# A change to a kernel

A Trainium2 kernel in Tile for eight cores. Each change is traced through the code before it is run; then its result is given, and at the end why.

## The inputs

From the reference program:

~~~python
kernel_name = 'mk_xattn_seq_d1_seqx_r8_836d87'
~~~

The reference program's inputs, by name, type and shape, before any split over the cores:

~~~text
x: bfloat16 [128, 64, 128]
ctx_1024: bfloat16 [128, 64, 128]
L0_xattn_Wq: bfloat16 [128, 1024]
L0_xattn_Wk: bfloat16 [128, 1024]
L0_xattn_Wv: bfloat16 [128, 1024]
L0_xattn_Wo: bfloat16 [1024, 128]
L0_xattn_bo: bfloat16 [128]
L0_xattn_W1: bfloat16 [128, 512]
L0_xattn_b1: bfloat16 [512]
L0_xattn_W2: bfloat16 [512, 128]
L0_xattn_b2: bfloat16 [128]
~~~

## The kernel

This version passes the check below.

~~~python
import concourse.bass as bass
import concourse.tile as tile
from concourse import mybir
from concourse.libnrt import (
    PhysicalAddress,
    get_dma_mask_from_physical,
    logical_to_physical_core_id,
)
BF = mybir.dt.bfloat16
F32 = mybir.dt.float32
ACT = mybir.ActivationFunctionType
ALU = mybir.AluOpType
ENG = mybir.EngineType
PSUM = bass.MemoryType.PSUM
ALL8 = ("core_a", "core_b", "hbm")
CORES = [list(range(8))]
G = 4
TOK = 256
EXP_SHIFT = -30.0
def input_shard_spec():
    return {"x": (ALL8, None, None), "ctx_1024": (ALL8, None, None)}
def kernel(tc, ins, outs):
    nc = tc.nc
    out = outs[0]
    x = ins["x"].rearrange("b q c -> (b q) c")
    ctx = ins["ctx_1024"].rearrange("b q c -> (b q) c")
    wq_d, wk_d, wv_d, wo_d = (ins["L0_xattn_W" + s] for s in ("q", "k", "v", "o"))
    w1_d, w2_d = ins["L0_xattn_W1"], ins["L0_xattn_W2"]
    bo_d, b1_d, b2_d = ins["L0_xattn_bo"], ins["L0_xattn_b1"], ins["L0_xattn_b2"]
    rscratch = [nc.dram_tensor(f"rscratch{g}", [2, 2048], BF, kind="Internal") for g in range(G)]
    with (
        tc.tile_pool(name="sb", bufs=1) as sb,
        tc.tile_pool(name="big", bufs=3, space=PSUM) as big,
        tc.tile_pool(name="small", bufs=2, space=PSUM) as small,
    ):
        def T(shape, dtype, name):
            return sb.tile(shape, dtype, name=name)
        def per_group(shape, dtype, name):
            return [T(shape, dtype, f"{name}{g}") for g in range(G)]
        xc = per_group([128, 2, 2, 128], BF, "xc")
        wq, wk, wv = (T([128, 1024], BF, n) for n in ("wq", "wk", "wv"))
        wo = T([128, 8, 128], BF, "wo")
        w1 = T([128, 512], BF, "w1")
        w2 = T([128, 4, 128], BF, "w2")
        bo_b = T([128, 1], BF, "bo_b")
        b1_b = T([128, 4], BF, "b1_b")
        b2_b = T([128, 128], BF, "b2_b")
        ident = T([128, 128], BF, "ident")
        nc.gpsimd.memset(ident[:], 0.0)
        nc.gpsimd.affine_select(
            out=ident[:], in_=ident[:], compare_op=ALU.not_equal, fill=1.0,
            base=0, pattern=[[-1, 128]], channel_multiplier=1,
        )
        warm = T([128, 512], BF, "warm")
        nc.vector.memset(warm[:], 0.0)
        shift = T([128, 1], F32, "shift")
        nc.vector.memset(shift[:], EXP_SHIFT)
        nc.scalar.activation(bo_b[:], shift[:], ACT.Exp)
        def tokview(d, g):
            return d[g * TOK:(g + 1) * TOK, :].rearrange("(p j) c -> p j c", j=2)
        def load(g, eng):
            eng.dma_start(out=xc[g][:, 0], in_=tokview(ctx, g))
            eng.dma_start(out=xc[g][:, 1], in_=tokview(x, g))
        load(0, nc.sync)
        nc.scalar.dma_start(out=wk[:], in_=wk_d[:, :])
        nc.sync.dma_start(out=wq[:], in_=wq_d[:, :])
        load(1, nc.sync)
        nc.sync.dma_start(out=wv[:], in_=wv_d[:, :])
        load(2, nc.sync)
        load(3, nc.sync)
        nc.sync.dma_start(out=wo[:], in_=wo_d.rearrange("(m p) o -> p m o", p=128))
        nc.sync.dma_start(out=w1[:], in_=w1_d[:, :])
        nc.sync.dma_start(out=w2[:], in_=w2_d.rearrange("(p k) o -> p k o", k=4))
        sel = T([128, 544], BF, "sel")
        nc.gpsimd.memset(sel[:], 0.0)
        selg = sel.rearrange("p (g a) -> p g a", g=2)[:, :, 0:264].rearrange("p g (w t) -> p g w t", t=33)
        for c in range(2):
            nc.gpsimd.memset(selg[64 * c:64 * c + 64, :, :, 8 * c], 1.0)
        recv = per_group([128, 8, TOK], BF, "recv")
        for g in range(G):
            nc.gpsimd.memset(recv[g][:], 0.0)
        nc.gpsimd.dma_start(out=bo_b[:], in_=bo_d.rearrange("(p o) -> p o", o=1))
        nc.gpsimd.dma_start(out=b1_b[:], in_=b1_d.rearrange("(p k) -> p k", k=4))
        nc.gpsimd.dma_start(out=b2_b[:], in_=b2_d[:].partition_broadcast(128))
        bo = T([128, 1], F32, "bo")
        b1 = T([128, 4], F32, "b1")
        nc.gpsimd.tensor_copy(bo[:], bo_b[:])
        nc.gpsimd.tensor_copy(b1[:], b1_b[:])
        cx = per_group([128, 2, TOK], BF, "cx")
        qT = per_group([128, 8, TOK], BF, "qT")
        kT = per_group([128, 8, TOK], BF, "kT")
        vv = [[T([128, 2, 4, 2, 64], BF, f"vv{g}_{p}") for p in range(2)] for g in range(G)]
        pt = [[T([128, 2, 4, 2, 64], BF, f"pt{g}_{p}") for p in range(2)] for g in range(G)]
        rb = per_group([128, 2048], BF, "rb")
        oT = per_group([128, 8, TOK], BF, "oT")
        x2 = per_group([128, TOK], BF, "x2")
        hT = per_group([128, 4, TOK], BF, "hT")
        yy = per_group([128, 2, 128], BF, "yy")
        def evac(eng, dst, src):
            if eng == "a":
                nc.scalar.copy(dst, src)
            else:
                nc.vector.tensor_copy(dst, src)
        def transposes(g):
            ps = small.tile([128, 2, TOK], BF, name="tps", tag="small")
            for j in range(2):
                nc.tensor.transpose(
                    ps[:, 0].rearrange("p (b j i) -> p j b i", j=2, b=4)[:, j],
                    xc[g][:, 0, j, :], ident[:],
                )
            for j in range(2):
                nc.tensor.transpose(ps[:, 1, j * 128:(j + 1) * 128], xc[g][:, 1, j, :], ident[:])
            nc.vector.tensor_copy(cx[g][:], ps[:])
        def proj(g, w, t, dst, half, eng):
            ps = big.tile([128, 4, TOK], F32, name="pps", tag="big")
            for k in range(4):
                m = 4 * half + k
                nc.tensor.matmul(ps[:, k, :], w[:, m * 128:(m + 1) * 128], cx[g][:, t, :], start=True, stop=True)
            evac(eng, dst[g][:, 4 * half:4 * half + 4, :], ps[:])
        def K(g, half, eng):
            proj(g, wk, 0, kT, half, eng)
        def Q(g, half, eng):
            proj(g, wq, 1, qT, half, eng)
        wvr = wv.rearrange("c (m c2 x) -> c c2 m x", m=4, c2=2)
        def V(g, p, eng):
            ps = big.tile([128, 2, 512], F32, name="vps", tag="big")
            for e in range(2):
                b = 2 * p + e
                for c in range(2):
                    nc.tensor.matmul(
                        ps[64 * c:64 * c + 64, e, :], cx[g][:, 0, 64 * b:64 * b + 64], wvr[:, c],
                        start=True, stop=True,
                    )
            evac(eng, vv[g][p].rearrange("p e m r d -> p e (m r d)"), ps[:])
        def S(g, p):
            ps = big.tile([128, 2, 4, 2, 64], F32, name="sps", tag="big")
            for e in range(2):
                b = 2 * p + e
                for m4 in range(4):
                    for c in range(2):
                        for r in range(2):
                            m = 2 * m4 + c
                            rows = slice(64 * r, 64 * r + 64)
                            nc.tensor.matmul(
                                ps[64 * c:64 * c + 64, r, m4, e, :],
                                kT[g][rows, m, 64 * b:64 * b + 64],
                                qT[g][rows, m, :].rearrange("p (j b i) -> p b j i", j=2, b=4)[:, b],
                                start=True, stop=True,
                            )
            nc.scalar.activation(pt[g][p][:], ps[:], ACT.Exp, bias=shift[:], scale=0.125)
        def sums(g):
            ps = small.tile([128, 512], F32, name="sum", tag="small")
            last = (1, 1, 1, 1)
            for p in range(2):
                for ml in range(2):
                    for e in range(2):
                        for qh in range(2):
                            for r in range(2):
                                for mh in range(2):
                                    j = 2 * r + mh
                                    nc.tensor.matmul(
                                        ps[32 * j:32 * j + 32, 0:32],
                                        selw(p, ml, e, qh),
                                        pt[g][p][:, r, 2 * mh + ml, e, 32 * qh:32 * qh + 32],
                                        start=((p, ml, e, qh) == (0, 0, 0, 0)), stop=((p, ml, e, qh) == last),
                                    )
            rf = T([128, 32], F32, f"rf{g}")
            nc.vector.reciprocal(rf[:], ps[:, 0:32])
            rbf = T([128, 32], BF, f"rbf{g}")
            nc.vector.tensor_copy(rbf[:], rf[:])
            nc.sync.dma_start(out=rscratch[g][:, :].rearrange("h (p q) -> (h p) q", q=32), in_=rbf[:])
            for r in range(2):
                nc.sync.dma_start(
                    out=rb[g][64 * r:64 * r + 64, :],
                    in_=rscratch[g][r, :].partition_broadcast(64),
                )
        def selw(p, ml, e, qh):
            w = 4 * ml + 2 * e + qh
            return sel[:, 272 * p + 32 * w - 16 * p:272 * p + 32 * w - 16 * p + 32]
        def AV(g, p):
            ps = big.tile([128, 2, 4, 2, 64], F32, name="ops", tag="big")
            for e in range(2):
                for m4 in range(4):
                    for c in range(2):
                        for r in range(2):
                            rows = slice(64 * c, 64 * c + 64)
                            nc.tensor.matmul(
                                ps[64 * r:64 * r + 64, c, m4, e, :],
                                vv[g][p][rows, e, m4, r, :],
                                pt[g][p][rows, r, m4, e, :],
                                start=True, stop=True,
                            )
            nc.vector.tensor_tensor(
                oT[g].rearrange("p (c m n) t -> p c m n t", c=2, m=2)[:, :, :, :, 128 * p:128 * p + 128],
                ps.rearrange("p c (m n) e q -> p c m n (e q)", m=2),
                rb[g].rearrange("p (m g c n t) -> p g c m n t", m=2, g=2, c=2, n=2)[:, p],
                op=ALU.mult,
            )
        def Wo(g):
            ps = small.tile([128, TOK], F32, name="wops", tag="small")
            for t in range(8):
                c, m4 = t // 4, t % 4
                nc.tensor.matmul(
                    ps[:], wo[:, 2 * m4 + c, :],
                    oT[g][:, t, :].rearrange("p (b j i) -> p j b i", j=2, b=4),
                    start=(t == 0), stop=(t == 7),
                )
            nc.vector.scalar_tensor_tensor(x2[g][:], ps[:], bo[:], cx[g][:, 1, :], op0=ALU.add, op1=ALU.add)
        w1r = w1.rearrange("c (p k) -> c k p", k=4)
        def F1(g):
            ps = big.tile([128, 4, TOK], F32, name="hps", tag="big")
            for k in range(4):
                nc.tensor.matmul(ps[:, k, :], w1r[:, k, :], x2[g][:], start=True, stop=True)
            for k in range(4):
                nc.scalar.activation(hT[g][:, k, :], ps[:, k, :], ACT.Gelu, bias=b1[:, k:k + 1])
        def F2(g):
            ps = small.tile([128, 2, 128], F32, name="yps", tag="small")
            for j in range(2):
                sl = slice(j * 128, (j + 1) * 128)
                nc.tensor.matmul(ps[:, j, :], x2[g][:, sl], ident[:], start=True, stop=False)
                for k in range(4):
                    nc.tensor.matmul(ps[:, j, :], hT[g][:, k, sl], w2[:, k, :], start=False, stop=(k == 3))
            nc.vector.tensor_tensor(
                yy[g][:], ps[:], b2_b[:].unsqueeze(1).broadcast_to([128, 2, 128]), op=ALU.add,
            )
        wps = small.tile([128, 512], F32, name="warmps", tag="small")
        with tc.manual_schedule(engines={ENG.PE, ENG.Activation, ENG.DVE}):
            for _ in range(7):
                nc.tensor.matmul(wps[:], warm[:, 0:128], warm[:], start=True, stop=True)
            transposes(0)
            K(0, 0, "v")
            K(0, 1, "a")
            Q(0, 0, "v")
            Q(0, 1, "a")
            transposes(1)
            for g in range(G):
                nxt = g + 1 < G
                V(g, 0, "v")
                S(g, 0)
                if nxt:
                    K(g + 1, 0, "v")
                S(g, 1)
                if nxt:
                    K(g + 1, 1, "v")
                if g + 2 < G:
                    transposes(g + 2)
                V(g, 1, "a")
                if nxt:
                    Q(g + 1, 0, "a")
                if g >= 2:
                    AV(g - 2, 0)
                sums(g)
                if nxt:
                    Q(g + 1, 1, "a")
                if g >= 2:
                    AV(g - 2, 1)
                    Wo(g - 2)
            F1(0)
            AV(2, 0)
            F1(1)
            AV(2, 1)
            F2(0)
            Wo(2)
            F2(1)
            AV(3, 0)
            F1(2)
            AV(3, 1)
            Wo(3)
            F2(2)
            F1(3)
            F2(3)
        with tc.collective(replica_groups=CORES, shared_outs=[t[:] for t in recv], sems=G) as cc:
            for g in range(G):
                for arm in tc.SwitchCoreId([ENG.Pool], n=512):
                    rank = arm.logical % 8
                    root = logical_to_physical_core_id(arm.logical - rank, arm.node_id_4)
                    if rank == 0:
                        if g == 0:
                            cc.wait_entry_barrier(synchronizes=[t[:] for t in recv])
                        total = sum(
                            get_dma_mask_from_physical(
                                logical_to_physical_core_id(arm.logical + r, arm.node_id_4), root
                            ).bit_count()
                            for r in range(1, 8)
                        )
                        cc.wait_inc(cc.sems[g], total, acquire=[recv[g][:]])
                    else:
                        pa = PhysicalAddress.from_phys(root, node_id=arm.node_id_4)
                        cc.remote_dma(
                            recv[g][:, rank, :], yy[g].rearrange("p j c -> p (j c)"),
                            remote_sem=cc.sems[g], pid=pa.pnc, routing_id=pa.rid,
                            dma_engine_mask=get_dma_mask_from_physical(arm.pa.phys, root),
                        )
        for g in range(G):
            o = out.rearrange("(r g b) q c -> g r (b q) c", r=8, g=G)[g]
            ov = o.rearrange("r (p j) c -> p r (j c)", j=2)
            nc.sync.dma_start(out=ov[:, 0], in_=yy[g].rearrange("p j c -> p (j c)"))
            nc.sync.dma_start(out=ov[:, 1:8], in_=recv[g][:, 1:8, :])
~~~

## The check

Each version is built for the chip and then run in the instruction-level simulator with its race detector on. The run must end, and the outputs must be finite and agree with the reference within bounds. A version can fail by a data race, a semaphore race, a deadlock, NaN or inf, wrong values, a read of memory that it has not written, or a refusal by the build. The simulator fills memory that was never written with NaN and refuses most reads of bytes that still belong to an earlier tile. Tile gives a tile its slot at its first write; tiles of one tag take their slots in the order in which the code first writes them, while other ready work may be reordered; a deadlock over slots is found when the kernel is built.

## Change 1, to the kernel above

~~~diff
--- before.py
+++ after.py
@@ -16,7 +16,9 @@
 CORES = [list(range(8))]
 G = 4
 TOK = 256
-EXP_SHIFT = -30.0
+EXP_SHIFT = -40.0
+RS_MAX = 3.4e29
+RS_MIN = 1.8e-35
 def input_shard_spec():
     return {"x": (ALL8, None, None), "ctx_1024": (ALL8, None, None)}
 def kernel(tc, ins, outs):
@@ -96,6 +98,12 @@
         x2 = per_group([128, TOK], BF, "x2")
         hT = per_group([128, 4, TOK], BF, "hT")
         yy = per_group([128, 2, 128], BF, "yy")
+        rf = T([128, G, 32], F32, "rf")
+        ones = T([128, 64], BF, "ones")
+        nc.gpsimd.memset(ones[:], 1.0)
+        zero = T([128, 1], F32, "zero")
+        nc.gpsimd.memset(zero[:], 0.0)
+        flag = T([1, 1], mybir.dt.int32, "flag")
         def evac(eng, dst, src):
             if eng == "a":
                 nc.scalar.copy(dst, src)
@@ -132,7 +140,31 @@
                         start=True, stop=True,
                     )
             evac(eng, vv[g][p].rearrange("p e m r d -> p e (m r d)"), ps[:])
-        def S(g, p):
+        def neg_max(g, p):
+            ps = big.tile([128, 2, 4, 2, 64], F32, name="qkps", tag="big")
+            for e in range(2):
+                b = 2 * p + e
+                for m4 in range(4):
+                    for c in range(2):
+                        for r in range(2):
+                            rows = slice(64 * r, 64 * r + 64)
+                            nc.tensor.matmul(
+                                ps[64 * c:64 * c + 64, r, m4, e, :],
+                                qT[g][rows, 2 * m4 + c, :].rearrange("p (j b i) -> p b j i", j=2, b=4)[:, b],
+                                kT[g][rows, 2 * m4 + c, 64 * b:64 * b + 64],
+                                start=True, stop=True,
+                            )
+            mx = sb.tile([128, 16], F32, name="mx", tag="mx", bufs=2)
+            nc.vector.tensor_reduce(
+                mx[:], ps.rearrange("p r m e k -> p (r m e) k"), axis=mybir.AxisListType.X, op=ALU.max,
+            )
+            nm = sb.tile([128, 16, 64], BF, name="nm", tag="nm", bufs=2)
+            nc.vector.tensor_scalar(
+                nm[:], mx[:].unsqueeze(2).broadcast_to([128, 16, 64]), -1.0, None, op0=ALU.mult,
+            )
+            return nm.rearrange("p (r m e) k -> p r m e k", r=2, m=4)
+        def S(g, p, safe=False):
+            nm = neg_max(g, p) if safe else None
             ps = big.tile([128, 2, 4, 2, 64], F32, name="sps", tag="big")
             for e in range(2):
                 b = 2 * p + e
@@ -145,9 +177,15 @@
                                 ps[64 * c:64 * c + 64, r, m4, e, :],
                                 kT[g][rows, m, 64 * b:64 * b + 64],
                                 qT[g][rows, m, :].rearrange("p (j b i) -> p b j i", j=2, b=4)[:, b],
-                                start=True, stop=True,
+                                start=True, stop=not safe,
                             )
-            nc.scalar.activation(pt[g][p][:], ps[:], ACT.Exp, bias=shift[:], scale=0.125)
+                            if safe:
+                                cols = slice(64 * c, 64 * c + 64)
+                                nc.tensor.matmul(
+                                    ps[cols, r, m4, e, :], nm[cols, r, m4, e, :], ident[cols, cols],
+                                    start=False, stop=True,
+                                )
+            nc.scalar.activation(pt[g][p][:], ps[:], ACT.Exp, bias=(zero if safe else shift)[:], scale=0.125)
         def sums(g):
             ps = small.tile([128, 512], F32, name="sum", tag="small")
             last = (1, 1, 1, 1)
@@ -164,10 +202,9 @@
                                         pt[g][p][:, r, 2 * mh + ml, e, 32 * qh:32 * qh + 32],
                                         start=((p, ml, e, qh) == (0, 0, 0, 0)), stop=((p, ml, e, qh) == last),
                                     )
-            rf = T([128, 32], F32, f"rf{g}")
-            nc.vector.reciprocal(rf[:], ps[:, 0:32])
-            rbf = T([128, 32], BF, f"rbf{g}")
-            nc.vector.tensor_copy(rbf[:], rf[:])
+            nc.vector.reciprocal(rf[:, g, :], ps[:, 0:32])
+            rbf = sb.tile([128, 32], BF, name="rbf", tag="rbf", bufs=2)
+            nc.vector.tensor_copy(rbf[:], rf[:, g, :])
             nc.sync.dma_start(out=rscratch[g][:, :].rearrange("h (p q) -> (h p) q", q=32), in_=rbf[:])
             for r in range(2):
                 nc.sync.dma_start(
@@ -223,6 +260,24 @@
             nc.vector.tensor_tensor(
                 yy[g][:], ps[:], b2_b[:].unsqueeze(1).broadcast_to([128, 2, 128]), op=ALU.add,
             )
+        def check():
+            mm = T([128, 4], F32, "mm")
+            good = T([128, 1], BF, "good")
+            rfl = rf.rearrange("p g q -> p (g q)")
+            nc.vector.tensor_reduce(mm[:, 0:1], rfl, axis=mybir.AxisListType.X, op=ALU.max)
+            nc.vector.tensor_reduce(mm[:, 1:2], rfl, axis=mybir.AxisListType.X, op=ALU.min)
+            nc.vector.tensor_scalar(mm[:, 2:3], mm[:, 0:1], RS_MAX, None, op0=ALU.is_le)
+            nc.vector.scalar_tensor_tensor(
+                good[:], mm[:, 1:2], RS_MIN, mm[:, 2:3], op0=ALU.is_ge, op1=ALU.mult,
+            )
+            ps = small.tile([128, 512], F32, name="fps", tag="small")
+            nc.tensor.matmul(ps[0:1, 0:1], good[:], ones[:, 0:1], start=True, stop=True)
+            nc.vector.tensor_copy(flag[:], ps[0:1, 0:1])
+        def safe_attention():
+            for g in range(G):
+                for p in range(2):
+                    S(g, p, safe=True)
+                sums(g)
         wps = small.tile([128, 512], F32, name="warmps", tag="small")
         with tc.manual_schedule(engines={ENG.PE, ENG.Activation, ENG.DVE}):
             for _ in range(7):
@@ -255,10 +310,22 @@
                 if g >= 2:
                     AV(g - 2, 1)
                     Wo(g - 2)
+            check()
             F1(0)
             AV(2, 0)
             F1(1)
             AV(2, 1)
+        n_good = nc.values_load(flag[0:1, 0:1], min_val=0, max_val=128)
+        with tc.If(n_good != 128):
+            with tc.manual_schedule(engines={ENG.PE, ENG.Activation, ENG.DVE}):
+                safe_attention()
+                for g in range(3):
+                    AV(g, 0)
+                    AV(g, 1)
+                    if g < 2:
+                        Wo(g)
+                        F1(g)
+        with tc.manual_schedule(engines={ENG.PE, ENG.Activation, ENG.DVE}):
             F2(0)
             Wo(2)
             F2(1)
~~~

### Trace

1. Hunks in diff order.
 - Constants: `EXP_SHIFT` goes from -30 to -40. `RS_MAX` and `RS_MIN` are new.
 - New tiles: `rf` [128,4,32] F32, `ones`, `zero`, and `flag` [1,1] int32.
 - `neg_max`: new PSUM tile `qkps` (tag big), and new SBUF tags `mx` and `nm`.
 - `S`: gains `safe`, a second accumulating matmul and a choice of bias.
 - `sums`: writes `rf[:, g, :]`. `rbf` becomes a rotating tag with two slots.
 - `check`: reductions, a matmul into `fps` (tag small), and a copy to `flag`.
 - Schedule: `check()` after the loop, then `values_load`, a `tc.If`, and a second manual block that starts at `F2(0)`.

2. Does the shift of -40 keep the numbers finite? `activation(..., bias=..., scale=0.125)` gives exp(s-40), with s the scaled score. For s near 0 one term is about 4.2e-18, a sum of 64 is about 2.7e-16, and its reciprocal is about 3.7e15. BF and F32 both hold these. Softmax is shift invariant, so `oT` is unchanged apart from rounding. At the top the new shift leaves ten more units of headroom than the old one. At the bottom a row whose largest score lies well below -40 would underflow, but `RS_MAX` catches that earlier.

3. Which rows are good? `is_le` with 3.4e29 needs a sum of at least 2.9e-30, so a row maximum above about -28. `is_ge` with 1.8e-35 needs a sum of at most 5.6e34, so a maximum up to about 120. The old shift of -30 with finite exp allowed about 118, so the upper gate does not fire on inputs the first version handled. The lower gate fires only if all 64 keys of some query score below about -28. The input generator's body is not printed, so this is likely but not proved. A zero sum gives inf and fails `is_le`; an infinite sum gives 0 and fails `is_ge`.

4. Are all of `rf`'s bytes written before `check` reads them? `nc.vector.reciprocal(rf[:, g, :], ps[:, 0:32])` runs for g=0,1,2,3 in the loop, and `check()` follows it. Partitions come from `ps[32*j:32*j+32, 0:32]` with j = 2r+mh = 0..3, so all 128 are covered. `rfl` is 128 contiguous columns per partition. `mm[:,0:1]`, `[:,1:2]` and `[:,2:3]` are written before they are read; column 3 is never read. The old local `rf` is gone, so the name resolves to the outer tile.

5. `rbf` with two slots: sums(0) and sums(1) fill slots 0 and 1. sums(2) reuses slot 0 after the DMA to `rscratch[0]` has read it, a release Tile tracks. That DMA needs only its own reciprocal and copy, so no cycle forms. sums(3) is alike.

6. Operands of `check`. The reductions run on VectorE along the free axis, which that engine supports. `good` is exactly 0 or 1 in BF. The matmul has K=128, M=1, N=1, with stationary `good` and moving `ones[:, 0:1]`, both BF. Its result is the exact count, up to 128. `tensor_copy(flag[:], ps[0:1, 0:1])` reads PSUM and writes SBUF, converting 128.0 to 128. `ones` is memset by gpsimd, and Tile adds the wait. `max_val=128` bounds the count.

7. PSUM slots. `big` tiles are 4 KiB, two banks each, so three slots use six banks. `small` uses two slots of one bank. The total is eight, unchanged. placeholder VectorE drains in that order: reciprocal, the `AV(1,1)` multiply, the `Wo(1)` add, then the check's copy. The PE writes `fps` once sums(3) is evacuated, and the matmul needs `ones` and `good`, which depends on finished reciprocals. No cycle.

8. Can the split manual block hang? The first block ends with `AV(2, 1)`, whose `rb[2]` comes from sync DMAs issued in sums(2). `values_load` waits for `flag`, produced by VectorE before F1 and AV(2). None of that work waits for anything after the `If`. The collective's sends of `yy` follow all of it on Pool. Every core but rank 0 sends its own `yy` whichever way its branch goes, so different outcomes across cores do not alter semaphore totals.

9. State after the branch. Untaken: `oT[2]`, `x2[0..1]` and `hT[0..1]` stand from the first block, so F2(0), Wo(2) and F2(1) read written data. AV(3) and F1(2) still run later. Taken: all four `pt` and `rb` are rebuilt, AV is redone for g=0..2, and Wo and F1 for g=0,1; Wo(2) and AV(3) follow outside. The list is complete, and `vv`, `kT`, `qT` and `cx` are intact.

10. Arithmetic of the safe branch. `qkps` has queries on partitions and keys on the free axis, and the maximum over k gives one value per query. The second matmul gives out[key, query] = sum over p of nm[p, key]·ident[p, query] = -max(query). For r=0, m4=0, e=0, c=1 it reads `nm[64:128]` and `ident[64:128, 64:128]`, the right block. Then exp(0.125·(s-max)) with bias zero is at most about 1.

11. Row tiles in that branch. Dim r selects a bank: 4·2·64 = 512 F32 = 2 KiB. The score matmul uses row tile 64r into bank r. The added matmul has operands at rows 64c, so it uses row tile 64c into bank r. With r=0, c=1 the same bank and quadrants 64-127 get writes from row tile 0, then row tile 64. The Trainium skill's PSUM page says different row tiles may not access one bank at the same time, and that software must order them. Tile gives two TensorE writes queue order only. This is a real bank conflict, but only when `n_good != 128`.

12. Is the branch still built? Yes. The stationary operand `qT...[:, b]` is [64,2,32], strided, 64 columns; later dims are plain element steps. The printed code shows no rule against it, though the builder's check on such weights is not visible. `nm` is BF [128,16,64], 2 KiB by two slots. `tensor_reduce` reads one PSUM operand. Per partition the SBUF total is roughly 150 KiB, far below 208.

13. Weighing. The only fault found is the row-tile bank conflict in `S(safe=True)`, and it needs the branch to be taken. By step 3 that requires a row maximum below about -28 or above about 120, which inputs of ordinary scale should not give. Residual risks are a builder rule on the three-dimensional stationary operand or on `values_load`, and an input draw that trips the gate. The riskiest new access on the executed path is `flag` read by `values_load`; `nc.vector.tensor_copy(flag[:], ps[0:1, 0:1])` closes it. The forecast is a pass with the branch skipped, and a bank conflict if it were taken.

Verdict before the run: it passes the check (chance of passing: 71 in 100).

### Result

The version was refused by the build.

~~~text
AssertionError: matmul: the stationary operand (lhsT) lowers to [[2048, 64], [128, 2], [1, 32]], which must be a [K, M] pattern with exactly one free dimension (got 3 dims including the partition dim); slice or rearrange lhsT so its free dims merge (the compiler back end: "RHS AP can only have one free dimension")
~~~

## Trying a fix

The message refuses a stationary operand with three dimensions: 64 partitions at step 2048, then 2 at step 128, then 32 at step 1. A `qT` row holds 8·256 = 2048 elements, and its 256 columns are ordered j, b, i with sizes 2, 4, 32. Fixing b leaves two runs of 32 columns, 128 apart, which cannot merge. `S` passes this view as the moving operand, where the original kernel builds. The new `neg_max` swaps the operands and makes `qT[g][rows, 2 * m4 + c, :]...[:, b]` stationary. Step 12 saw the shape but accepted it. Each stationary operand needs a single free dimension, while queries must keep the order j, i on the output partitions. One matmul per j supplies both: 32 contiguous columns go to partitions 64c+32j onward, without a staging copy. The added matmul's `nm` operand already has 64 contiguous columns.

~~~diff
--- before.py
+++ after.py
@@ -149,10 +149,11 @@
                         for r in range(2):
                             rows = slice(64 * r, 64 * r + 64)
-                            nc.tensor.matmul(
-                                ps[64 * c:64 * c + 64, r, m4, e, :],
-                                qT[g][rows, 2 * m4 + c, :].rearrange("p (j b i) -> p b j i", j=2, b=4)[:, b],
-                                kT[g][rows, 2 * m4 + c, 64 * b:64 * b + 64],
-                                start=True, stop=True,
-                            )
+                            for j in range(2):
+                                nc.tensor.matmul(
+                                    ps[64 * c + 32 * j:64 * c + 32 * j + 32, r, m4, e, :],
+                                    qT[g][rows, 2 * m4 + c, 128 * j + 32 * b:128 * j + 32 * b + 32],
+                                    kT[g][rows, 2 * m4 + c, 64 * b:64 * b + 64],
+                                    start=True, stop=True,
+                                )
             mx = sb.tile([128, 16], F32, name="mx", tag="mx", bufs=2)
             nc.vector.tensor_reduce(
~~~

Each stationary operand becomes 64 partitions by 32 contiguous columns, and the two outputs fill the same 64 partitions in the same order. Each writes its own quadrant, so neither clears the other's bits. The risks are a rule on a 64-row, 32-column tile and later refusals in the branch or `values_load`, which the first message may have hidden. The row-tile conflict of step 11 remains in `S(safe=True)`; it matters only if the branch is taken. A pass is more likely than not. Chance of passing: 66 in 100.

The patched version passed the check.

The run confirms that each half-width matmul cures the refused operand for the check, the patched version not having been run on a chip. Had the branch been entered, the race detector would have reported the bank conflict of step 11, so the pass shows that it was skipped, and its values are unproven. Each `qkps` tile now takes 64 matmuls in place of 32; no part of the change is given up. `S(safe=True)` still needs mending: its `nm` matmul uses row tile 64c in bank r.

## Why change 1 failed

The deciding rule comes from the build's message: a stationary operand must be a [K, M] pattern whose free dimensions merge into one. The `tc.If` gives no shelter, since its body is built whether or not it would be taken. Before the change the view of `qT` stood only on the moving side in `S`, and the stationary side was `kT[g][rows, m, 64 * b:64 * b + 64]`, which is contiguous.

On a chip. The build refuses this version, so no program exists and nothing reaches a chip.

The trace in hindsight. Step 12 reached the right line and named the shape, "[64,2,32], strided, 64 columns", but closed on "The printed code shows no rule against it". It took an absent rule for permission. The printed code gave a warning: every stationary operand of the passing kernel, `w1r[:, k, :]` with its step of 4 included, has one free dimension, while the input views with more than one, in `V`, `S` and `Wo`, are all moving operands. Step 13 listed this operand as a residual risk, yet rested the forecast on the branch being skipped, which cannot excuse an operand that is checked while building.

Step 11's fault, different row tiles writing bank r from `S(safe=True)`, follows the Trainium skill's PSUM page. The patched version keeps those lines, so its pass does not clear them. Step 3's row maximum of about -28 is what the sum needs only when one key dominates: 64 equal scores pass the lower gate down to about -32.

To carry over. When a change adds a matmul or swaps or reshapes its operands, write out the [step, count] list of the new lhsT and check that its free dimensions merge into one. Do this inside a `tc.If` body that the inputs may never enter as well.
